# A change to a kernel

A Trainium2 kernel in raw Bass. Each change is traced through the code before it is run; then its result is given, and at the end why.

## The inputs

From the reference program:

~~~python
kernel_name = 'mk_vit_tower_d1_tok_img768_r4_be7ed4'
~~~

The reference program's inputs, by name, type and shape:

~~~text
x: float32 [64, 224, 224, 3]
L0_tok_W: float32 [768, 192]
L0_tok_b: float32 [192]
L0_attn_Wq: float32 [192, 192]
L0_attn_Wk: float32 [192, 192]
L0_attn_Wv: float32 [192, 192]
L0_attn_Wproj: float32 [192, 192]
L0_ffn_Wr: float32 [192, 8]
L0_ffn_w1: float32 [8, 192, 768]
L0_ffn_w3: float32 [8, 192, 768]
L0_ffn_w2: float32 [8, 768, 192]
L0_ffn_s1: float32 [192, 768]
L0_ffn_s3: float32 [192, 768]
L0_ffn_s2: float32 [768, 192]
~~~

## The kernel

This version passes the check below. Parts that the changes do not touch are left out, as marked.

~~~python
from contextlib import ExitStack
import numpy as np
import concourse.bass as bass
from concourse import mybir
ALU = mybir.AluOpType
ACT = mybir.ActivationFunctionType
AX = mybir.AxisListType
F32 = mybir.dt.float32
F16 = mybir.dt.float16
U32 = mybir.dt.uint32
I32 = mybir.dt.int32
B, GRID, PATCH = 64, 14, 16
S = GRID * GRID
N = B * S
D, NH, HD = 192, 12, 16
# ... lines 16 to 21 left out
E, INNER = 8, 768
MI = INNER // 128
CAP = -(-N * 2 * 5 // (E * 4))
SLOTS = E * CAP
# ... lines 26 to 31 left out
QK_SCALE = 2.0 ** 5
# ... lines 33 to 39 left out
HELD = 64
# ... lines 41 to 47 left out
QKS = 2 * NEAR
QKU = 2 * QKS
VECTOR_STEPS = 74
class Tally:
    def __init__(self):
        self.base, self.n = 0, 0
    def step(self, ins, sem):
        self.n += 1
        ins.then_inc(sem, 1)
# ... lines 57 to 60 left out
        self.start, self.per = self.base + self.n, per
# ... lines 62 to 69 left out
TURNS = {
    "pre": TOK,
    "pro": NEXT + TOK,
    "first": NEXT + TOK,
# ... lines 74 to 81 left out
PAIRS = 2 * NH // 2
# ... lines 83 to 86 left out
XT = 126
XR = CAP // 8 - 3 * XT
XU = 3 * XT + XR
XUNITS = E * CAP // XU
SPARE = XU
def fills(kind, u, pos):
    def jobs(kind, before=99):
# ... lines 94 to 102 left out
def parts_of(kind):
    return (kind in ("first", "mid", "late", "last"), kind in ("pro", "first", "mid", "late"),
            kind in ("mid", "late", "last", "end"), kind in ("pre", "pro", "first", "mid"))
def turns(eng, turn):
    turn("pre", -2, 0, 0)
    turn("pro", -1, 0, 1)
    turn("first", 0, 0, 0)
    with eng.Fori(0, (MIDS - 1) // 2) as j:
# ... lines 111 to 118 left out
def unit_rows(ap, u):
    return ap[bass.ds(u * UT, UT), :].rearrange("(t p) d -> p t d", p=TP)
def image_rows(ap, u, b):
    rows = ap[bass.ds(u * UT, UT), :].rearrange("(i r) d -> r i d", r=S)
# ... lines 123 to 127 left out
def columns(x2_t, at, n):
    return x2_t.rearrange("(k p) n -> p k n", k=2)[:, :, bass.ds(at, n)]
# ... lines 130 to 143 left out
def turned_columns(qk_t, at, rows):
    return qk_t[:, 0:NH * QKU].rearrange("p (g t) -> p g t", g=NH)[:, :, at:at + rows]
def turned_uses(kind, u, prior, slot, ahead):
    if kind in ("pro", "first"):
        return 1
    return prior + 2 if ahead else prior + 2 - slot
def attention(nc, dram):
    with ExitStack() as ctx:
        def sb(name, shape, dt=F32):
            return ctx.enter_context(nc.sbuf_tensor(name, shape, dt))
        def sem(name):
            return ctx.enter_context(nc.semaphore(name))
# ... lines 156 to 162 left out
        w_route = sb("w_route", [128, 2 * E])
# ... lines 164 to 189 left out
        logits = [sb(f"logits{s}", [E, UT]) for s in range(2)]
# ... lines 191 to 198 left out
        consts_in, zeroed, zero_set = sem("consts_in"), sem("zeroed"), sem("zero_set")
        patches_in = [sem(f"patches_in{s}") for s in range(2)]
        full = [sem(f"bank_full{b}") for b in range(NB)]
        free = [sem(f"bank_free{b}") for b in range(NB)]
        names = ("normed_ready roped scored copied_out gelued crossed multiplied_x inverted weighted floored attended "
                 "y_ready qk_rotated qk_hi spread_ready rstd_ready x2_ready vector_steps presets spacer biased h_kept x2t_spacer")
        (normed_ready, roped, scored, copied_out, gelued, crossed, multiplied_x, inverted, weighted, floored, attended,
         y_ready, qk_rotated, qk_hi, spread_ready, rstd_ready, x2_ready, vec, presets, spacer, biased, h_kept, x2t_spacer) = (
             map(sem, names.split()))
        rows_out = [sem(f"rows_out{s}") for s in range(2)]
        x2t_out = [sem(f"x2t_out{s}") for s in range(2)]
        logits_out = [sem(f"logits_out{s}") for s in range(2)]
        qk_turned = [[sem(f"qk_turned{i}{s}") for s in range(2)] for i in range(2)]
        held_in = [sem(f"held_in{s}") for s in range(2)]
# ... lines 213 to 216 left out
        def _(sp):
# ... lines 218 to 221 left out
            def turn(kind, u, prior, slot):
                prev = 1 - slot
                pairs, has_next, has_prev, has_tokens = parts_of(kind)
                if has_tokens and kind != "pre" and not (isinstance(u, int) and u >= UNITS - 3):
                    sp.wait_ge(normed_ready, 4 * u + 8)
                    sp.sem_inc(x2t_spacer, 1)
                    sp.dma_start(patches[prev][:, 0:KP * UT], dram["patches"][bass.ds((u + 3) * 128, 128), :])\
                      .then_inc(patches_in[prev], 16)
                if has_next:
                    if has_prev:
                        sp.wait_ge(attended, PAIRS * u)
                        sp.sem_inc(x2t_spacer, 1)
                    for pos in VV:
                        sp.wait_ge(free[pos % NB], fills(kind, u, pos))
                        sp.sem_inc(x2t_spacer, 1)
                    for b in range(2):
                        held = v_held[prev][HELD * b:HELD * b + HELD, :, b, :]
                        part = v[prev][0:HELD].rearrange("p (i b) h d -> p i b (h d)", b=2)[:, :, b, :]
                        sp.dma_start(held, part).then_inc(held_in[prev], 16)
                def turn_rotated(image):
                    sp.wait_ge(roped, 4 * u + 6 + 2 * image)
                    sp.sem_inc(x2t_spacer, 1)
# ... lines 244 to 247 left out
                if has_next:
                    if has_prev:
                        sp.wait_ge(scored, PAIRS * u)
                        sp.sem_inc(x2t_spacer, 1)
                    turn_rotated(0)
                if has_prev:
                    sp.wait_ge(x2_ready, 4 * u)
                    sp.sem_inc(x2t_spacer, 1)
# ... lines 256 to 260 left out
                if has_prev:
                    for pos in X2T:
                        sp.wait_ge(free[pos % NB], fills(kind, u, pos))
                        sp.sem_inc(x2t_spacer, 1)
# ... lines 265 to 268 left out
                    sp.sem_inc(x2t_spacer, 1)
                    sp.dma_start(dram["logits"][:, bass.ds((u - 1) * UT, UT)], logits[prev][:]).then_inc(logits_out[prev], 16)
# ... lines 271 to 276 left out
        def _(act):
# ... lines 278 to 282 left out
            def turn(kind, u, prior, slot):
# ... lines 284 to 288 left out
                def copy_scores(u, n, opens):
# ... lines 290 to 293 left out
                    nc.scalar.activation(x_pair[:, n % 4], score[n % 2][:, :, 0:PACKED], ACT.Copy,
                                         scale=QK_SCALE ** -2).then_inc(copied_out, 1)
                for n in range(PAIRS):
                    if pairs and n < PAIRS - 1:
                        copy_scores(u, n + 1, kind == "first" and n < 3)
                    if n == PAIRS - 1 and has_next:
                        copy_scores(u + 1, 0, kind == "pro")
                    if pairs:
                        pair = PAIRS * u + n
                        act.wait_ge(copied_out, pair + 1)
                        if kind != "first" or n >= 4:
                            act.wait_ge(attended, pair - 3)
                        nc.scalar.activation(weights[:, n % 4], x_pair[:, n % 4], ACT.Gelu, scale=SCORE_SCALE)\
# ... lines 307 to 350 left out
                    if n == 11 and has_prev:
                        act.wait_ge(logits_out[prev], 16 * prior + 16)
                        copy_out(ROUTE[0], logits[prev][:], E)
# ... lines 354 to 356 left out
        def _(dve):
# ... lines 358 to 362 left out
            for s in range(2):
                dve.sem_inc(rows_out[s], 64)
                dve.sem_inc(x2t_out[s], 16)
                dve.sem_inc(logits_out[s], 16)
# ... lines 367 to 383 left out
            def spread_of(which, src):
# ... lines 385 to 388 left out
                dve.sem_inc(spacer, 1)
# ... lines 390 to 423 left out
            def turn(kind, u, prior, slot):
# ... lines 425 to 429 left out
                for n in range(PAIRS):
                    if pairs:
                        pair = PAIRS * u + n
                        if n < PAIRS - 1:
                            if kind != "first" or n >= 1:
# ... lines 435 to 443 left out
                    if pairs:
                        dve.wait_ge(multiplied_x, pair + 1)
                        if kind != "first" or n >= 2:
# ... lines 447 to 456 left out
                    if n in (3, 4) and has_next:
# ... lines 458 to 474 left out
                        dve.sem_inc(qk_rotated, 2)
# ... lines 476 to 502 left out
            turn("first", 0, 0, 0)
            with dve.Fori(0, (MIDS - 1) // 2) as j:
# ... lines 505 to 510 left out
        def _(pool):
# ... lines 512 to 517 left out
            def cross(u, n, opens):
                pool.wait_ge(gelued, PAIRS * u + n + 1)
                if not opens:
                    pool.sem_inc(spacer, 1)
# ... lines 522 to 524 left out
            def turn(kind, u, prior, slot):
                pairs, has_next, has_prev, has_tokens = parts_of(kind)
                for n in range(PAIRS):
                    if pairs:
                        cross(u, n, kind == "first" and n == 0)
# ... lines 530 to 535 left out
        def _(pe):
# ... lines 537 to 542 left out
            def turn(kind, u, prior, slot):
# ... lines 544 to 553 left out
                def transposed(jobs, src):
                    for k, pos in enumerate(jobs):
                        out = room(pos)
                        for t, (at, rows) in enumerate(zip(TILE_AT, TILE_ROWS)):
                            last = nc.tensor.transpose(out[0:KD, at:at + rows], src[0:rows, t, k * KD:(k + 1) * KD],
                                                       ident[0:rows, 0:rows])
                        last.then_inc(full[pos % NB], 1)
                def product(out, lhs, t, rhs, width):
                    for k in range(2):
                        last = nc.tensor.matmul(out, wide(lhs, k, t), rhs[:, k, 0:width], start=(k == 0), stop=(k == 1))
                    return last
                def tokens(n):
                    pos, at = TOK[n // 2], n % 2 * D
                    out = room(pos) if n % 2 == 0 else bank[pos % NB]
                    for i in range(KP):
                        last = nc.tensor.matmul(out[:, at:at + D], wide(patches[slot], i, n), tok_w[:, i, :],
# ... lines 570 to 572 left out
                for n in range(PAIRS):
# ... lines 574 to 577 left out
                    if n == PAIRS - 1 and has_next:
                        pe.wait_ge(qk_turned[0][prev], 32 * turned_uses(kind, u, prior, slot, True))
                        scores("first" if kind == "pro" else "mid", u + 1, 0, qk_t[prev])
                    if pairs and n >= LAG:
                        if n == LAG:
                            pe.wait_ge(held_in[slot], 32 if kind == "first" else 32 * (prior + 1 - slot) + 32)
# ... lines 584 to 617 left out
                    if n == 9 and has_prev:
                        pe.wait_ge(x2_ready, 4 * u)
                        for pos, turn_part in zip(X2T, (turn_near, turn_far)):
                            out = room(pos)
                            for t, (at, rows) in enumerate(zip(TILE_AT, TILE_ROWS)):
                                last = turn_part(nc, out[:, at:at + rows], x2[prev][0:rows, t, :], ident[0:rows, 0:rows])
# ... lines 624 to 627 left out
                    if n == 11 and has_prev:
                        pos = X2T[0]
                        pe.wait_ge(free[pos % NB], fills(kind, u, pos))
                        out = room(ROUTE[0])[0:E, 0:UT]
# ... lines 632 to 635 left out
            def scores(kind, u, n, qk_t):
                image, at = n // (PAIRS // 2), 2 * (n % (PAIRS // 2))
                if kind != "first" or n >= 2:
                    pe.wait_ge(copied_out, PAIRS * u + n - 1)
                first = image * QKS
                for part in range(3):
                    for c, head in enumerate((at, at + 1)):
                        p = QW * (head % 2)
                        out = score[n % 2][:, c, :]
                        q = qk_t[p:p + QR, head // 2 * QKU + first:]
                        k = qk_t[p:p + QR, (NH // 2 + head // 2) * QKU + first:]
                        if part == 0:
                            nc.tensor.matmul(out[:, LAST:PACKED], k[:, 0:NEAR], q[:, 0:S], start=True, stop=True)
                        elif part == 1:
# ... lines 650 to 655 left out
            def attend(kind, u, n, v, held):
                image, at = n // (PAIRS // 2), 2 * (n % (PAIRS // 2))
                pe.wait_ge(floored, PAIRS * u + n + 1)
                if at == 0 and kind != "first":
                    pe.wait_ge(y_ready, 2 * u + image - 1)
                out = y_sum[image][:, 0:2 * NH * VW].rearrange("p (b h d) -> p b h d", b=2, d=VW)
                for c, head in enumerate((at, at + 1)):
# ... lines 663 to 672 left out
def routing(nc, dram, slot_of, entry, T):
    ROUNDS, TRIALS, CHUNKS = 15, 3, 128 // E
    CUT = N // CHUNKS // 8
    with ExitStack() as ctx:
        def sb(name, shape, dt=F32):
            return ctx.enter_context(nc.sbuf_tensor(name, shape, dt))
        def sem(name):
            return ctx.enter_context(nc.semaphore(name))
        full3 = [128, E, PER]
        probs, first, second, keep, key, scratch, running, carry = (
            sb(n, full3) for n in ("probs", "first_choice", "second_choice", "keep", "key", "scratch", "running", "carry"))
        top, norm, best, w1, w2 = (sb(n, [128, PER]) for n in ("top", "norm", "best", "w1", "w2"))
        before = sb("before", [128, 128])
        same = sb("same", [128, 128])
        same16 = sb("same16", [128, 128], F16)
        rank = sb("rank", [128, E])
        base = sb("base", [128, E])
        place = sb("place", [128, E])
# ... lines 691 to 694 left out
        levels = sb("levels", [128, E, 2], I32)
# ... lines 696 to 700 left out
        (logits_in, bits_in, consts_in, entry_in, shifted, powered, vec, keyed, keys_out, keys_in, compared, totalled,
         settled, level_out, levels_in, enlarged, ranked, summed, spacer) = map(sem, (
# ... lines 703 to 708 left out
        def _(sp):
# ... lines 710 to 718 left out
            load_weights(sp, dram, T, E)
# ... lines 720 to 723 left out
            sp.dma_start(levels[:], each.to_broadcast([128, E, 2])).then_inc(levels_in, 16)
# ... lines 725 to 732 left out
        def _(pool):
            n = 0
            pool.wait_ge(T.weights_hi, 3)
            for raw, hi, lo, last in lower_parts(T, 0):
# ... lines 737 to 741 left out
                if last:
                    pool.sem_inc(T.weights_lo, 1)
        @block.tensor
        def _(pe):
# ... lines 746 to 750 left out
            with pe.Fori(0, ROUNDS) as i:
# ... lines 752 to 757 left out
            for n in range(2):
                pe.wait_ge(ranked, n + 1)
                nc.tensor.matmul(offset[:, n, 0:E], before[:], running[:, :, PER - 1], start=True, stop=True).then_inc(summed, 1)
        @block.vector
        def _(dve):
# ... lines 763 to 803 left out
            choose(first, w1)
            step(nc.vector.scalar_tensor_tensor(probs[:], first[:], -2.0, probs[:], ALU.mult, ALU.add))
# ... lines 806 to 811 left out
            tt(key[:], first[:], per_token(w1), ALU.mult)
            tt(scratch[:], second[:], per_token(w2), ALU.mult)
            tt(key[:], key[:], scratch[:], ALU.add)
            tt(scratch[:], first[:], second[:], ALU.add)
# ... lines 816 to 823 left out
            with dve.Fori(0, ROUNDS) as i:
                chain.enter(i, 6)
                tt(trial[:], level[:, 0:1].to_broadcast([128, TRIALS]), bits[:, bass.ds(i * TRIALS, TRIALS)], ALU.bitwise_or)
# ... lines 827 to 832 left out
                dve.sem_inc(spacer, 1)
                for t in range(TRIALS):
                    step(nc.vector.copy_predicated(level[:, 0:1], enough[:, t:t + 1], trial[:, t:t + 1]))
                    if t < TRIALS - 1:
                        dve.sem_inc(spacer, 1)
# ... lines 838 to 848 left out
            tt(place[:], room, offset[:, 0, 0:E], ALU.subtract)
# ... lines 850 to 853 left out
            tt(place[:], base[:], offset[:, 1, 0:E], ALU.add)
# ... lines 855 to 857 left out
            for c, choice in enumerate((first, second)):
# ... lines 859 to 861 left out
TOKEN_SCALE, WEIGHT_SCALE, HIDDEN_SCALE = 2.0 ** 6, 2.0 ** 6, 2.0 ** 4
WHOLE = tuple((t * 128, 128) for t in range(ST // 128))
SHORT = tuple((t * 128, 128) for t in range(TAIL // 128))
ROUTED = tuple((t * XT, XT) for t in range(3)) + ((3 * XT, XR),)
assert TAIL == 256 and SHARED % 2 == 1 and XUNITS == 8 * E and ROUTED[-1][0] + XR == XU
# ... lines 867 to 871 left out
    def sb(name, shape, dt=F32):
        return ctx.enter_context(nc.sbuf_tensor(f"ffn_{name}", shape, dt))
# ... lines 874 to 883 left out
    def sb(name, shape, dt=F32):
        return ctx.enter_context(nc.sbuf_tensor(f"ffn_{name}", shape, dt))
# ... lines 886 to 891 left out
    T.gate, T.up, T.out = (
        [ctx.enter_context(nc.psum_tensor(f"ffn_{name}{b}", [128, 512], F32)) for b in range(2)]
        for name in ("gate", "up", "out"))
# ... lines 895 to 897 left out
def load_weights(sp, dram, T, e):
    for dst, src in zip(T.raw, ("w1", "w3", "w2")):
        sp.dma_start(dst[:], dram[src][bass.ds(e * 128, 128), :]).then_inc(T.raw_in, 16)
def weights_hi(nc, T, ws):
    for raw, hi in zip(T.raw, T.w_hi[ws]):
        nc.scalar.activation(hi[:], raw[:], ACT.Copy, scale=WEIGHT_SCALE).then_inc(T.weights_hi, 1)
def lower_parts(T, ws):
    near, far, whole = slice(0, INNER), slice(INNER, 2 * INNER), slice(0, MI * D)
    for n, parts in enumerate(((near, far), (near, far), (whole,))):
        for part in parts:
            yield T.raw[n][:, part], T.w_hi[ws][n][:, part], T.w_lo[ws][n][:, part], part is parts[-1]
def weights_lo(nc, T, ws):
    for raw, hi, lo, last in lower_parts(T, ws):
# ... lines 911 to 913 left out
def tokens_hi(nc, T, slot, near, far, n):
    nc.scalar.activation(T.near_hi[slot][:, 0:n], near, ACT.Copy, scale=TOKEN_SCALE).then_inc(T.tokens_hi, 1)
    nc.scalar.activation(T.far_again[slot][D - 128:128, 0:n], far[D - 128:128], ACT.Copy, scale=TOKEN_SCALE)
    nc.scalar.activation(T.far[slot][:, 0:n], far, ACT.Copy, scale=TOKEN_SCALE).then_inc(T.tokens_hi, 1)
def tokens_lo(nc, dve, T, g, slot, near, far, n):
    dve.wait_ge(T.tokens_hi, 2 * g + 2)
    nc.vector.scalar_tensor_tensor(T.near_lo[slot][:, 0:n], near, TOKEN_SCALE, T.near_hi[slot][:, 0:n],
                                   ALU.mult, ALU.subtract).then_inc(T.tokens_lo, 1)
    low = T.far[slot][D - 128:128, 0:n]
    nc.vector.scalar_tensor_tensor(low, far, TOKEN_SCALE, low, ALU.mult, ALU.subtract).then_inc(T.tokens_lo, 1)
def tensor_pair(nc, pe, T, g, slot, ws, n, pair):
    if pair == 0:
        pe.wait_ge(T.tokens_lo, 2 * g + 6)
    near_hi, near_lo, far, far_again = (x[slot][:, 0:n] for x in (T.near_hi, T.near_lo, T.far, T.far_again))
    top, low = slice(0, D - 128), slice(D - 128, 128)
    for m in (2 * pair, 2 * pair + 1):
        pe.wait_ge(T.multiplied, MI * g + m + 1)
        near = slice(m * 128, (m + 1) * 128)
        beyond = slice(INNER + m * 128, INNER + (m + 1) * 128)
        for out, hi, lo in ((T.gate[m % 2], T.w_hi[ws][0], T.w_lo[ws][0]), (T.up[m % 2], T.w_hi[ws][1], T.w_lo[ws][1])):
            out = out[:, 0:n]
            nc.tensor.matmul(out, hi[:, near], near_hi, start=True, stop=False)
            nc.tensor.matmul(out, hi[:, near], near_lo, start=False, stop=False)
            nc.tensor.matmul(out, lo[:, near], near_hi, start=False, stop=False)
            nc.tensor.matmul(out, hi[:, beyond], far, start=False, stop=False)
    for m in (2 * pair, 2 * pair + 1):
        beyond = slice(INNER + m * 128, INNER + (m + 1) * 128)
        nc.tensor.matmul(T.gate[m % 2][:, 0:n], T.w_lo[ws][0][top, beyond], far[top], start=False, stop=True)\
          .then_inc(T.gated, 1)
        nc.tensor.matmul(T.up[m % 2][:, 0:n], T.w_lo[ws][1][low, beyond], far_again[low], start=False, stop=True)\
          .then_inc(T.gated, 1)
def tensor_out(nc, pe, T, g, slot, ws, tiles, third):
    if third == 0:
        pe.wait_ge(T.lo_ready, MI * g + MI + 2)
    w_hi, w_lo = (w[ws][2][:].rearrange("p (m n) -> p m n", m=MI) for w in (T.w_hi, T.w_lo))
    per = len(tiles) // 2
    share = len(tiles) * MI // 3
    for k in range(third * share, (third + 1) * share):
        t, m = divmod(k, MI)
        n, c = divmod(t, per)
        if m == 0 and c == 0:
            pe.wait_ge(T.out_used, 2 * g + n + 1)
        at, rows = tiles[t]
        out = T.out[n][0:rows, c * D:(c + 1) * D]
        hi, lo = T.hidden_hi[slot][:, m, at:at + rows], T.hidden_lo[slot][:, m, at:at + rows]
        nc.tensor.matmul(out, hi, w_hi[:, m, :], start=(m == 0), stop=False)
        nc.tensor.matmul(out, hi, w_lo[:, m, :], start=False, stop=False)
        last = nc.tensor.matmul(out, lo, w_hi[:, m, :], start=False, stop=(m == MI - 1))
        if m == MI - 1 and c == per - 1:
            last.then_inc(T.out_full, 1)
def scalar_unit(nc, act, T, g, slot, n, split):
    def hi(m):
        act.wait_ge(T.multiplied, MI * g + m + 3)
        nc.scalar.copy(T.hidden_hi[slot][:, m, 0:n], T.hidden[:, m % 2, 0:n]).then_inc(T.hi_ready, 1)
    for m in range(MI):
        act.wait_ge(T.gated, 2 * (MI * g + m + 1))
        act.wait_ge(T.multiplied, MI * g + m + 1)
        nc.scalar.activation(T.silu[:, m % 2, 0:n], T.gate[m % 2][:, 0:n], ACT.Silu,
                             scale=1.0 / (TOKEN_SCALE * WEIGHT_SCALE)).then_inc(T.silued, 1)
        if m:
            hi(m - 1)
        if m == 3:
            split()
    hi(MI - 1)
def vector_unit(nc, dve, T, g, slot, n, split):
    def lo(m):
        dve.wait_ge(T.hi_ready, MI * g + m + 1)
        nc.vector.tensor_tensor(T.hidden_lo[slot][:, m, 0:n], T.hidden[:, m % 2, 0:n], T.hidden_hi[slot][:, m, 0:n],
                                ALU.subtract).then_inc(T.lo_ready, 1)
    for m in range(MI):
        dve.wait_ge(T.silued, MI * g + m + 1)
        dve.wait_ge(T.lo_ready, MI * g + m + 1)
        nc.vector.scalar_tensor_tensor(T.hidden[:, m % 2, 0:n], T.up[m % 2][:, 0:n],
                                       HIDDEN_SCALE / (TOKEN_SCALE * WEIGHT_SCALE), T.silu[:, m % 2, 0:n],
                                       ALU.mult, ALU.mult).then_inc(T.multiplied, 1)
        if m:
            lo(m - 1)
        if m == 3:
            split()
    lo(MI - 1)
def shared_units(eng, unit):
    unit(0, 0, 0, WHOLE)
    with eng.Fori(0, (SHARED - 3) // 2) as j:
        unit(2 * j + 1, j, 1, WHOLE)
        unit(2 * j + 2, j + 1, 0, WHOLE)
    unit(SHARED - 2, (SHARED - 3) // 2, 1, WHOLE)
# ... lines 1000 to 1014 stand in the diff
    expert(E - 1, 0)
def opening(e, i):
    return isinstance(e, int) and e == 0 and i == 0
def closing(e, i, last):
    return isinstance(e, int) and e == E - 1 and i >= last
def ffn(nc, dram, T, slot_of, entry):
    with ExitStack() as ctx:
        def sb(name, shape, dt=F32):
            return ctx.enter_context(nc.sbuf_tensor(name, shape, dt))
        def sem(name):
            return ctx.enter_context(nc.semaphore(name))
        ffn_units(ctx, nc, T)
        x_t = [sb(f"x_t{s}", [128, 2, ST]) for s in range(2)]
        base = [sb(f"base{s}", [128, 4, D]) for s in range(2)]
# ... lines 1029 to 1043 stand in the diff
        @block.sync
        def _(sp):
            sp.dma_start(ident[:], dram["ident"]).then_inc(ident_in, 16)
            def unit(g, half, slot, tiles):
                n = columns_of(tiles)
                sp.wait_ge(T.tokens_lo, 2 * g + 2)
                sp.sem_inc(load_spacer, 1)
                sp.dma_start(x_t[slot][:, :, 0:n], columns(dram["x2_t"], g * ST, n)).then_inc(xt_in[slot], 16)
                sp.wait_ge(T.out_used, 2 * g)
                sp.sem_inc(load_spacer, 1)
                sp.dma_start(base[slot][:, 0:len(tiles), :], shared_rows(dram["h2"], g, tiles))\
                  .then_inc(base_in[slot], 16)
                if isinstance(g, int) and g == 0:
# ... lines 1057 to 1083 stand in the diff
            for t in range(PER):
                for c in range(2):
                    n = 2 * t + c
                    if t:
                        pool.wait_ge(dispatched[c], 16 * t)
                        pool.sem_inc(spacer, 1)
                    nc.gpsimd.indirect_dma_start(
                        out=dram["table"][:, :],
# ... lines 1092 to 1137 stand in the diff
            pe.wait_ge(ident_in, 16)
            def turn(v, half, slot):
                pe.wait_ge(rows_in[slot], 64 * half + 64)
                for t, (at, height) in enumerate(ROUTED):
                    src = rows[slot][0:height, t, :]
                    eye = ident[0:height, 0:height]
                    turn_near(nc, turned[0][:, at:at + height], src, eye)
                    last = turn_far(nc, turned[1][:, at:at + height], src, eye)
                last.then_inc(turned_full, 1)
            def unit(g, half, slot, tiles):
                for part in range(3):
                    tensor_pair(nc, pe, T, g, slot, 0, columns_of(tiles), part)
                    if part == 0 and tiles is SHORT:
                        turn(0, 0, 0)
                    if not (isinstance(g, int) and g == 0):
                        tensor_out(nc, pe, T, g - 1, 1 - slot, 0, WHOLE, part)
            shared_units(pe, unit)
            def routed(e, ws, v, half, i):
                g = SHARED + v
                if i == 0:
                    pe.wait_ge(T.weights_lo, 3 * e + 6)
                for part in range(3):
                    tensor_pair(nc, pe, T, g, 1 - i % 2, ws, XU, part)
                    if part == 0 and not closing(e, i, 7):
                        turn(v + 1, half + i % 2, 1 - i % 2)
                    if opening(e, i):
                        tensor_out(nc, pe, T, g - 1, 0, 0, SHORT, part)
                    else:
                        tensor_out(nc, pe, T, g - 1, i % 2, 1 - ws if i == 0 else ws, ROUTED, part)
            expert_units(pe, routed)
            for part in range(3):
                tensor_out(nc, pe, T, SHARED + XUNITS - 1, 0, 0, ROUTED, part)
        @block.scalar
        def _(act):
            def store(g, slot, tiles):
                act.wait_ge(T.out_used, 2 * g + 4)
                act.dma_start(shared_rows(dram["out"], g, tiles), sums[slot][:, 0:len(tiles), :])\
                   .then_inc(sums_out[slot], 16)
            def split_shared(half, slot, n):
                act.wait_ge(xt_in[slot], 16 * half + 16)
                tokens_hi(nc, T, slot, x_t[slot][:, 0, 0:n], x_t[slot][:, 1, 0:n], n)
# ... lines 1179 to 1195 stand in the diff
                def split_next():
                    if tiles is SHORT:
                        split(0, 1)
                    elif isinstance(g, int) and g == SHARED - 2:
                        split_shared(half + 1, 0, TAIL)
                    else:
                        split_shared(half + slot, 1 - slot, ST)
                scalar_unit(nc, act, T, g, slot, columns_of(tiles), split_next)
                if not (isinstance(g, int) and g == 0):
                    store(g - 1, 1 - slot, WHOLE)
                if isinstance(g, int) and g == SHARED - 2:
                    act.wait_ge(T.raw_in, 96)
                    weights_hi(nc, T, 1)
            shared_units(act, unit)
            def routed(e, ws, v, half, i):
                g = SHARED + v
                def split_next():
                    if not closing(e, i, 7):
                        split(v + 1, i % 2)
                scalar_unit(nc, act, T, g, 1 - i % 2, XU, split_next)
                if i == 1 and not closing(e, i, 0):
                    act.wait_ge(T.raw_in, 48 * e + 144)
                    weights_hi(nc, T, 1 - ws)
# ... lines 1219 to 1227 stand in the diff
        def _(dve):
            for primed in (T.multiplied, T.lo_ready, T.out_used):
                dve.sem_inc(primed, 2)
            dve.sem_inc(T.tokens_lo, 4)
            for s in range(2):
                dve.sem_inc(sums_out[s], 16)
            def split_shared(g, slot, n):
                tokens_lo(nc, dve, T, g, slot, x_t[slot][:, 0, 0:n], x_t[slot][D - 128:128, 1, 0:n], n)
            def split(v, slot):
                tokens_lo(nc, dve, T, SHARED + v, slot, turned[0][:, 0:XU], turned[1][D - 128:128, 0:XU], XU)
            def add(g, half, slot, tiles):
                dve.wait_ge(base_in[slot], 16 * half + 16)
                dve.wait_ge(sums_out[slot], 16 * half + 16)
                per = len(tiles) // 2
                for n in range(2):
                    dve.wait_ge(T.out_full, 2 * g + n + 1)
                    nc.vector.scalar_tensor_tensor(
                        sums[slot][:, per * n:per * n + per, :],
                        T.out[n][:, 0:per * D].rearrange("p (t d) -> p t d", t=per),
                        1.0 / (HIDDEN_SCALE * WEIGHT_SCALE), base[slot][:, per * n:per * n + per, :],
                        ALU.mult, ALU.add).then_inc(T.out_used, 1)
            split_shared(0, 0, ST)
            def unit(g, half, slot, tiles):
                def split_next():
                    if tiles is SHORT:
                        split(0, 1)
                    elif isinstance(g, int) and g == SHARED - 2:
                        split_shared(g + 1, 0, TAIL)
                    else:
                        split_shared(g + 1, 1 - slot, ST)
                vector_unit(nc, dve, T, g, slot, columns_of(tiles), split_next)
                if not (isinstance(g, int) and g == 0):
                    add(g - 1, half - (1 - slot), 1 - slot, WHOLE)
                if isinstance(g, int) and g == SHARED - 2:
                    dve.wait_ge(T.weights_hi, 6)
                    weights_lo(nc, T, 1)
            shared_units(dve, unit)
            def routed(e, ws, v, half, i):
                g = SHARED + v
                def split_next():
                    if not closing(e, i, 7):
                        split(v + 1, i % 2)
                vector_unit(nc, dve, T, g, 1 - i % 2, XU, split_next)
                if i == 1 and not closing(e, i, 0):
                    dve.wait_ge(T.weights_hi, 3 * e + 9)
                    weights_lo(nc, T, 1 - ws)
                if opening(e, i):
                    add(g - 1, SHARED // 2, 0, SHORT)
            expert_units(dve, routed)
def build(nc, dram):
    with (nc.sbuf_tensor("slot_of", [128, PER * 2], U32) as slot_of,
          nc.sbuf_tensor("entry", [128, PER * 2 * 2], U32) as entry):
        attention(nc, dram)
        with ExitStack() as ctx:
            T = ffn_weights(ctx, nc)
            routing(nc, dram, slot_of, entry, T)
            ffn(nc, dram, T, slot_of, entry)
def rope_table():
    half = HD // 2
    freq = (np.float32(1.0) / np.power(np.float32(10000.0), np.arange(half, dtype=np.float32) / np.float32(half)))
    angle = np.arange(2 * NEAR, dtype=np.float32)[:, None] * freq.astype(np.float32)[None, :]
    table = np.stack([np.cos(angle), np.sin(angle)], 1).astype(np.float32) * np.float32(QK_SCALE)
    return np.ascontiguousarray(table.reshape(2, NEAR, 2, half).transpose(1, 0, 2, 3).reshape(NEAR, -1))
def causal_mask():
    last = np.arange(128)[:, None] <= HELD + np.arange(LAST)[None, :]
    near = np.arange(128)[:, None] <= np.arange(NEAR)[None, :]
    near[HELD:, 0:HELD] = near[0:HELD, 0:HELD]
    return np.concatenate([last, near], 1).astype(np.float32)
def halves(w):
    return np.ascontiguousarray(w.reshape(2, KD, -1).transpose(1, 0, 2).reshape(KD, -1))
def near_far(w):
    return np.concatenate([w[:128], np.concatenate([w[128:], w[128:]])], 1)
def inner_rows(w):
    return np.ascontiguousarray(w.reshape(MI, 128, D).transpose(1, 0, 2).reshape(128, -1))
def layout(x, L0_tok_W, L0_tok_b, L0_attn_Wq, L0_attn_Wk, L0_attn_Wv, L0_attn_Wproj, L0_ffn_Wr, L0_ffn_w1, L0_ffn_w3,
           L0_ffn_w2, L0_ffn_s1, L0_ffn_s3, L0_ffn_s2):
    p = x.reshape(UNITS, 2, GRID, PATCH, GRID, PATCH * 3).transpose(0, 3, 5, 1, 2, 4).reshape(UNITS, KP, 128, UT)
    split = np.arange(D).reshape(NH, HD // 2, 2).transpose(0, 2, 1).reshape(-1)
    entry = np.zeros((128, PER, 2, 2), np.uint32)
    entry[..., 0] = np.arange(N).reshape(128, PER)[:, :, None]
    empty = np.zeros((XUNITS + 2, XU, 2), np.uint32)
    empty[..., 0] = N + np.arange(XU)
    qkv = np.concatenate([L0_attn_Wq.T[:, split], L0_attn_Wk.T[:, split], L0_attn_Wv.T], 1)
    return {
# ... lines 1312 to 1321 left out
        "same": np.kron(np.eye(E, dtype=np.float32), np.ones((128 // E, 128 // E), np.float32)),
        "rank": np.tile(np.arange(E, 0, -1, dtype=np.float32), (128, 1)),
        "entry": entry.reshape(128, -1),
        "empty_table": empty.reshape(XUNITS + 2, -1),
        "base": np.tile(np.arange(E, dtype=np.float32) * CAP - SLOTS - 1, (128, 1)),
# ... lines 1327 to 1331 left out
def kernel(**inputs):
# ... lines 1333 to 1338 left out
    for n, shape, dt in (("h2", (N, D), F32), ("x2", (N + SPARE, D), F32), ("x2_t", (2 * 128, N), F32),
                         ("table", ((XUNITS + 2) * XU, 2), U32), ("logits", (E, N), F32), ("keys", (E, N), F32),
# ... lines 1341 to 1346 left out
~~~

## The check

Each version is built for the chip and then run in the instruction-level simulator with its race detector on. The run must end, and the outputs must be finite and agree with the reference within bounds. A version can fail by a data race, a semaphore race, a deadlock, NaN or inf, wrong values, a read of memory that it has not written, or a refusal by the build. The simulator fills memory that was never written with NaN and refuses most reads of bytes that still belong to an earlier tile. The race detector takes semaphore waits and drains, with what follows from them, as order. Queue order serves between TensorE's matmuls and transposes, except in the row-tile case below; on another engine it does not order a compute instruction's write after an earlier compute instruction's read, whatever the distance. It also counts as data races, when nothing orders them, two engines on one PSUM bank and 32-partition quadrant, reads included; two matmuls from different row tiles of one tiling mode into one bank and quadrant; and two Pool instructions in which different Q7 cores both read or both write the same 16 partitions, the cores being counted from each operand's start partition. A wait on an engine's compute instruction covers its earlier compute instructions. Most reads of SBUF or PSUM bytes last written under another tensor's name are refused, padding included.

## Change 1, to the kernel above

~~~diff
--- before.py
+++ after.py
@@ -1000,15 +1000,9 @@
     unit(SHARED - 1, (SHARED - 1) // 2, 0, SHORT)
 def expert_units(eng, unit):
     def expert(e, ws):
-        for i in (0, 1):
-            unit(e, ws, 8 * e + i, 4 * e, i)
-        with eng.Fori(1, 3) as j:
-            unit(e, ws, 8 * e + 2 * j, 4 * e + j, 2)
-            unit(e, ws, 8 * e + 2 * j + 1, 4 * e + j, 3)
-        for i in (6, 7):
-            unit(e, ws, 8 * e + i, 4 * e + 3, i)
-    for i in range(8):
-        unit(0, 1, i, i // 2, i)
+        for i in range(8):
+            unit(e, ws, 8 * e + i, 4 * e + i // 2, i)
+    expert(0, 1)
     with eng.Fori(0, (E - 2) // 2) as pair:
         expert(2 * pair + 1, 0)
         expert(2 * pair + 2, 1)
@@ -1029,15 +1023,14 @@
         sums = [sb(f"sums{s}", [128, 4, D]) for s in range(2)]
         rows = [sb(f"tokens{s}", [128, 4, D]) for s in range(2)]
         done = [sb(f"done{s}", [128, 4, D]) for s in range(2)]
-        ids = [sb(f"ids{s}", [128, 4, 2], U32) for s in range(2)]
-        kept = [sb(f"kept{s}", [128, 4, 2], U32) for s in range(2)]
+        ids = [sb(f"ids{i}", [128, 4, 2], U32) for i in range(8)]
         ident = sb("ident2", [128, 128])
         turned = [ctx.enter_context(nc.psum_tensor(f"turned{k}", [128, 512], F32)) for k in range(2)]
-        xt_in, base_in, sums_out, dispatched, ids_in, rows_in, scattered = (
+        xt_in, base_in, sums_out, dispatched, rows_in, scattered = (
             [sem(f"{n}{s}") for s in range(2)] for n in (
-                "xt_in", "base_in", "sums_out", "dispatched", "ids_in", "rows_in", "scattered"))
-        ident_in, turned_full, ids_kept, spacer, load_spacer = map(sem, (
-            "ident_in", "turned_full", "ids_kept", "pool_spacer", "load_spacer"))
+                "xt_in", "base_in", "sums_out", "dispatched", "rows_in", "scattered"))
+        ids_in = [sem(f"ids_in{i}") for i in range(8)]
+        ident_in, turned_full, spacer, load_spacer = map(sem, ("ident_in", "turned_full", "pool_spacer", "load_spacer"))
         block = ctx.enter_context(nc.Block())
         def shared_rows(ap, g, tiles):
             return ap[bass.ds(g * ST, columns_of(tiles)), :].rearrange("(t p) d -> p t d", p=128)
@@ -1057,27 +1050,26 @@
                     sp.wait_ge(T.weights_lo, 3)
                     load_weights(sp, dram, T, 0)
             shared_units(sp, unit)
-            def load_ids(v, slot):
+            def load_ids(v, i):
                 for at, width in ((0, 3), (3, 1)):
                     part = dram["table"][bass.ds(v * XU + at * XT, width * (XT if at == 0 else XR)), :]
                     height = XT if at == 0 else XR
-                    sp.dma_start(ids[slot][0:height, at:at + width, :], part.rearrange("(p t) c -> p t c", t=width))\
-                      .then_inc(ids_in[slot], 16)
+                    sp.dma_start(ids[i][0:height, at:at + width, :], part.rearrange("(p t) c -> p t c", t=width))\
+                      .then_inc(ids_in[i], 16)
             for s in range(2):
                 sp.wait_ge(dispatched[s], 16 * PER)
-            for s in range(2):
-                load_ids(s, s)
+            for i in range(4):
+                load_ids(i, i)
             def routed(e, ws, v, half, i):
                 if i == 0 and not closing(e, i, 0):
                     sp.wait_ge(T.weights_lo, 3 * e + 6)
                     sp.sem_inc(load_spacer, 1)
                     load_weights(sp, dram, T, e + 1)
-                if not closing(e, i, 6):
-                    sp.wait_ge(rows_in[i % 2], 64 * half + 64)
-                    sp.sem_inc(load_spacer, 1)
-                    sp.wait_ge(ids_kept, v + 1)
-                    sp.sem_inc(load_spacer, 1)
-                    load_ids(v + 2, i % 2)
+                if not closing(e, i, 4):
+                    if not (opening(e, 0) and i < 4):
+                        sp.wait_ge(scattered[i % 2], 64 * half - 64)
+                        sp.sem_inc(load_spacer, 1)
+                    load_ids(v + 4, (i + 4) % 8)
             expert_units(sp, routed)
         @block.gpsimd
         def _(pool):
@@ -1092,46 +1084,45 @@
                         out_offset=bass.IndirectOffsetOnAxis(ap=slot_of[:, n:n + 1], axis=0),
                         in_=entry[:, 2 * n:2 * n + 2], in_offset=None, bounds_check=SLOTS - 1, oob_is_err=False)\
                       .then_inc(dispatched[c], 16)
-            def gather(v, half, slot):
-                pool.wait_ge(ids_in[slot], 32 * half + 32)
+            def gather(uses, i):
+                slot = i % 2
+                pool.wait_ge(ids_in[i], 32 * uses + 32)
                 pool.sem_inc(spacer, 1)
                 for t, (_, height) in enumerate(ROUTED):
                     nc.gpsimd.indirect_dma_start(
                         out=rows[slot][0:height, t, :], out_offset=None, in_=dram["x2"][:, :],
-                        in_offset=bass.IndirectOffsetOnAxis(ap=ids[slot][0:height, t, 0:1], axis=0),
+                        in_offset=bass.IndirectOffsetOnAxis(ap=ids[i][0:height, t, 0:1], axis=0),
                         bounds_check=N + SPARE - 1, oob_is_err=False).then_inc(rows_in[slot], 16)
-            def scatter(v, slot):
+            def scatter(v, i):
+                slot = i % 2
                 pool.wait_ge(T.out_used, 2 * (SHARED + v) + 4)
                 pool.sem_inc(spacer, 1)
                 for t, (_, height) in enumerate(ROUTED):
                     nc.gpsimd.indirect_dma_start(
                         out=dram["out"][:, :],
-                        out_offset=bass.IndirectOffsetOnAxis(ap=kept[slot][0:height, t, 0:1], axis=0),
+                        out_offset=bass.IndirectOffsetOnAxis(ap=ids[i][0:height, t, 0:1], axis=0),
                         in_=done[slot][0:height, t, :], in_offset=None, bounds_check=N + SPARE - 1, oob_is_err=True,
                         compute_op=ALU.add).then_inc(scattered[slot], 16)
             for s in range(2):
-                gather(s, 0, s)
+                gather(0, s)
             def routed(e, ws, v, half, i):
-                slot = i % 2
-                if not (opening(e, 0) and i < 2):
-                    pool.wait_ge(scattered[slot], 64 * half)
-                    pool.sem_inc(spacer, 1)
-                nc.gpsimd.tensor_copy(kept[slot][0:XT, 0:3], ids[slot][0:XT, 0:3])
-                nc.gpsimd.tensor_copy(kept[slot][0:XR, 3], ids[slot][0:XR, 3]).then_inc(ids_kept, 1)
                 if not closing(e, i, 6):
                     pool.wait_ge(turned_full, v + 1)
                     pool.sem_inc(spacer, 1)
-                    gather(v + 2, half + 1, slot)
+                    gather(e if i < 6 else e + 1, (i + 2) % 8)
                 if opening(e, 0) and i == 1:
                     for s in range(2):
                         pool.wait_ge(sums_out[s], 16 * (SHARED // 2 + 2 - s))
                         pool.sem_inc(spacer, 1)
                 if not opening(e, i):
-                    scatter(v - 1, 1 - slot)
+                    if not (opening(e, 0) and i < 2):
+                        pool.wait_ge(scattered[i % 2], 64 * half)
+                        pool.sem_inc(spacer, 1)
+                    scatter(v - 1, (i - 1) % 8)
             expert_units(pool, routed)
             pool.wait_ge(scattered[0], 64 * XUNITS // 2)
             pool.sem_inc(spacer, 1)
-            scatter(XUNITS - 1, 1)
+            scatter(XUNITS - 1, 7)
             pool.wait_ge(scattered[1], 64 * XUNITS // 2)
         @block.tensor
         def _(pe):
@@ -1179,17 +1170,18 @@
             def split(v, slot):
                 act.wait_ge(turned_full, v + 1)
                 tokens_hi(nc, T, slot, turned[0][:, 0:XU], turned[1][:, 0:XU], XU)
-            def put(v, half, slot, first):
+            def put(v, half, uses, i, first):
+                slot = i % 2
                 if not first:
                     act.wait_ge(scattered[slot], 64 * half)
-                act.wait_ge(ids_kept, v + 1)
+                act.wait_ge(ids_in[i], 32 * uses + 32)
                 g = SHARED + v
                 for n in range(2):
                     act.wait_ge(T.out_full, 2 * g + n + 1)
                     for c, (_, height) in enumerate(ROUTED[2 * n:2 * n + 2]):
                         t = 2 * n + c
                         last = nc.scalar.activation(done[slot][0:height, t, :], T.out[n][0:height, c * D:(c + 1) * D],
-                                                    ACT.Copy, scale=kept[slot][0:height, t, 1:2].bitcast(F32))
+                                                    ACT.Copy, scale=ids[i][0:height, t, 1:2].bitcast(F32))
                     last.then_inc(T.out_used, 1)
             split_shared(0, 0, ST)
             def unit(g, half, slot, tiles):
@@ -1219,9 +1211,9 @@
                 if opening(e, i):
                     store(g - 1, 0, SHORT)
                 else:
-                    put(v - 1, half - (1 - i % 2), 1 - i % 2, opening(e, 0) and i in (1, 2))
+                    put(v - 1, half - (1 - i % 2), e if i else e - 1, (i - 1) % 8, opening(e, 0) and i in (1, 2))
             expert_units(act, routed)
-            put(XUNITS - 1, XUNITS // 2 - 1, 1, False)
+            put(XUNITS - 1, XUNITS // 2 - 1, E - 1, 7, False)
             for s in range(2):
                 act.wait_ge(sums_out[s], 16 * (SHARED // 2 + 2 - s))
         @block.vector
~~~

### Trace

**1. The hunks in order.**
- `expert_units`: the inner `Fori(1, 3)` goes. Every expert becomes eight unrolled units with real `i` 0..7, and the opening is `expert(0, 1)`.
- Declarations: `ids` grows from 2 to 8 tensors. `kept` and `ids_kept` go. `ids_in` becomes 8 semaphores.
- SP: `load_ids(v, i)` loads ahead by 4 instead of 2. Its waits on `rows_in` and `ids_kept` are replaced by one on `scattered`.
- Pool: `gather(uses, i)` and `scatter(v, i)` use `ids[i]`. The two `tensor_copy` go, and the wait on `scattered` moves after the gather.
- ACT: `put` gains `uses` and `i`, waits on `ids_in[i]`, and scales by `ids[i]`. The final calls use slot 7.

**2. Unit numbering.** Old: `unit(e, ws, 8*e+2*j, 4*e+j, 2)` for j = 1, 2, so v = 8e+2..8e+5. New: `8*e+i`, `4*e+i//2`, with i = 2..5 giving half 4e+1, 4e+1, 4e+2, 4e+2. These are the same numbers. Other users of `i` test, among others, `i % 2`, `i == 0`, `i == 1`, `closing(e, i, 0)`, `closing(e, i, 7)` and `opening(e, i)`. An `i` of 4 or 5 instead of 2 or 3 keeps its parity and hits none of the equality tests. `expert(0, 1)` passes `e = 0`, `ws = 1` as the old opening did. `opening(e, 0) and i in (1, 2)` is true only for integer e = 0.

**3. Space and shapes.** Each `ids` tensor is 4·2·4 = 32 bytes a partition. Eight instead of four is 128 bytes more, which is small. CAP = ceil(12544·10/32) = 3920, CAP//8 = 490, XR = 490−378 = 112. Reads are `[0:126, t]` for t < 3 and `[0:112, 3]`. `load_ids` writes exactly `[0:126, 0:3]` and `[0:112, 3:4]` under the same names. No read touches the unwritten rest.

**4. Semaphore count.** Six `ids_in` are added and one `ids_kept` is removed. The FFN part holds a few dozen against the 256 in the Trainium skill's overview. The names `ids_in0`..`ids_in7` are distinct.

**5. Which load fills which slot?** The prologue loads v = 0..3 into slots 0..3. Unit v then does `load_ids(v + 4, (i + 4) % 8)`:
- e=0, i=0: v=4 into slot 4. i=3: v=7 into slot 7. i=4: v=8 into slot 0.
- e=3, i=2: unit 26 loads v=30 into slot 6.
- e=7, i=3: unit 59 loads v=63 into slot 7. i ≥ 4 is skipped by `closing(e, i, 4)`.

All 64 units are loaded once, and slot i holds v = 8e+i on use e.

**6. Do the `uses` values agree?** Each load adds 16+16 = 32. `gather(e if i < 6 else e + 1, (i + 2) % 8)`: unit 8e+5 gathers v=8e+7 with use e, wait 32e+32. Unit 8e+6 gathers v=8e+8, slot 0, use e+1. Prologue `gather(0, s)` waits 32. In ACT, at i=0, `put` takes v−1 = 8e−1, slot 7, use e−1. At i=3 it takes slot 2, use e. The last `put(..., E - 1, 7, False)` waits 256 on slot 7, which has had eight loads. At e=0, i=0 `store` runs instead, so `uses = -1` is never formed. All agree.

**7. Can a load overwrite `ids` still in use?** Unit v writes the slot of v−4. SP waits `scattered[i % 2] >= 64 * half - 64`. For v=8, half=4: 192 on parity 0 means units 0, 2, 4 are scattered, and the slot written (4) belonged to unit 4. For v=4, half=2: 64 means unit 0, slot 0. For v=59, half=29: 1792 = 28 units of parity 1, the last being 55, which owned slot 7.

Readers of the old contents are:
- the scatter itself, whose completion is the wait;
- ACT's `scale=ids[i]...`, which precedes the `out_used` that `scatter` waits for, its later increment covering the earlier activations on ACT;
- the gather, whose `rows_in` PE waited for before `turned_full`, ahead of the products that lead to `out_full`, `out_used` and the scatter.

All three are ordered before the new load. The earlier load is ordered too, by the pool's wait on `ids_in`.

**8. Skipped waits at the opening.** `opening(e, 0) and i < 4` writes slots 4..7 for the first time. The skipped threshold would be −64 or 0. Those loads follow the waits `dispatched[s] >= 16 * PER`, so the table is complete.

**9. Can different increments meet the `scattered` wait?** A scatter is four DMAs of 16. The Trainium skill's DMA page warns that two DMAs in flight on one semaphore make partial counts meaningless. The suspicion is that scatters of v−4 and v−2 share a semaphore. At unit u, pool waits `scattered[i % 2] >= 64 * half`, which is unit u−2 complete, and then issues scatter(u−1). So scatter(2) at u=3 follows 64 on parity 1 (unit 1), and scatter(1) followed 64 on parity 0 (unit 0). Only one scatter is in flight at a time. The multiple 64k is reached only by all four of scatter k, with none of the next issued. The same chain keeps the accumulates into `out` serial from one scatter to the next, as the DMA page requires of accumulating DMAs on the same bytes.

**10. `ids_in` in the same light.** The next load of a slot is issued after scatter of its previous user, which follows both the pool's and ACT's waits on that value. No later increment can fill an earlier count.

**11. Moved pool wait.** `gather(v + 2)` now runs before unit v−2's scatter is known complete. It writes `rows[slot]`, reads `x2` and `ids[(i+2)%8]`; the scatter reads `done` and `ids[(i-2)%8]` and adds into `out`. These are disjoint. `rows[slot]` is free because `turned_full >= v + 1` means turn(v) has read it. ACT still waits `scattered[slot] >= 64 * half` before overwriting `done[slot]`. At i=1 of the opening, `sums_out` is still waited on before scatter(0), so plain stores come first. The final scatter waits for 2048 on parity 0, and the last wait takes 2048 on parity 1.

**12. Removed copies.** `kept` existed so `ids` could be reloaded early. Now scatter reads `ids[(i-1)%8]`, loaded under that name and waited for by pool at its gather. Slot 7 at i=0 holds v−1, since it is reloaded only at unit v+2 (i+4 ≡ 7 gives i=3 of the expert, unit 8e+3), after scatter(8e−1). ACT's operand is a `[P, 1]` fp32 view by `bitcast`, as before from `kept`, which is legal in SBUF.

**13. A cycle?** SP at unit v needs scatter(v−4). Pool at unit v needs ids of v+2, loaded at SP's unit v−2 after scatter(v−6), issued by pool at unit v−5. ACT's split(v+1) needs turn(v+1), which needs gather(v+1), issued by pool at unit v−1 ahead of scatter(v−2). Its ids came at SP unit v−3 after scatter(v−7). Every edge points backwards.

At i=0 SP also waits `weights_lo >= 3e+6`, met by DVE at i=1 of expert e−1 (or in the shared part for e=0). That needs `raw_in` from SP's load at i=0 of e−1, which is earlier. Raw reuse rests on that same wait, so SP running further ahead does not endanger `T.raw`.

**14. Spacers.** SP's wait is followed by `sem_inc(load_spacer, 1)` before its DMA. Each pool wait in `routed`, `gather` and `scatter` has its `spacer` before the next one or the DMA. ACT keeps the same number of waits as before in `put`.

**15. Weighing.** The paired loop body grows to 16 unrolled units, and register use in the builder is the remaining unknown; nothing printed turns it into a refusal. The riskiest new access is SP's reload of `ids[(i + 4) % 8]`, closed by `sp.wait_ge(scattered[i % 2], 64 * half - 64)` together with the serial scatters. No fault was found, so the forecast is that it passes.

Verdict before the run: it passes the check (chance of passing: 88 in 100).

### Result

The version passed the check. It also gave the right result on a Trainium2 chip.

## Why change 1 passed

A near version failed with a data race:

~~~text
RaceCondition: Single-core race (core 0)
READ(out_rows) without proper synchronization with prior op WRITE(out_rows) that updates scattered0 to 704, but this READ only waited on scattered0 >= 640. Both are SDMA packets (numbered per (queue, engine) ring, over the whole run, in the order their producers registered them): prior is packet #375 on SWDGE queue 0 (qPoolDynamic) engine 9; current is packet #383 on SWDGE queue 0 (qPoolDynamic) engine 9: same ring (engine 9), but no packet from #375 up to (not including) #383 carries DMB, and a bit on the later packet itself orders nothing before it. Remedy: DMB on the earlier packet (or one  [cut]
[cut]
~~~

From that version to this one:

~~~diff
--- before.py
+++ after.py
@@ -1116,4 +1116,7 @@
                         pool.sem_inc(spacer, 1)
                 if not opening(e, i):
+                    if not (opening(e, 0) and i < 2):
+                        pool.wait_ge(scattered[i % 2], 64 * half)
+                        pool.sem_inc(spacer, 1)
                     scatter(v - 1, (i - 1) % 8)
             expert_units(pool, routed)
~~~

The order that could most easily have broken is that of the accumulating scatters into `dram["out"]`. They alternate between `scattered[0]` and `scattered[1]`, and the change moves the Pool wait on them. The line that keeps them serial is `pool.wait_ge(scattered[i % 2], 64 * half)` before `scatter(v - 1, (i - 1) % 8)`.

The near version lacks exactly that wait. Its message names a write that brings `scattered0` to 704 = 64·11, the scatter of unit 20, and a read of `out_rows` ordered only after 640. The reader is likely the accumulate of unit 21. Its `out_used` wait covers ACT's `put` for unit 20, which waited for 640 on that semaphore, so of the units on `scattered0` only those up to 18 are covered.

With the line, Pool at unit 22 has half = 11, waits for 704, and only then issues scatter(21). The message finds no barrier between the two packets on one ring. The Trainium skill's DMA page gives the rule: an accumulate must wait for the semaphore of an earlier DMA that accesses the same bytes, and the same queue does not order them.

The same wait leaves one scatter in flight at a time. SP's `64 * half - 64` does not depend on it: ACT's `put` for unit v waits for the full count of scatter(v−2) before the `out_used` that scatter(v) waits for, so two scatters on one semaphore never overlap, and the count means that unit v−4 is done before its `ids` slot is reloaded. This version passed on the simulator and the chip; the near version on a chip is not run.

The trace in hindsight. The forecast was right. Step 9 decided it: it derives from the added wait that scatter(u−1) follows scatter(u−2) and cites the accumulate rule, which is what the near message shows.

Step 12 is false where it says "it is reloaded only at unit v+2". With v = 8e and i = 3 the reload is at unit 8e+3 = v+3, as its own bracket says; the conclusion stands.

Step 15 names SP's reload as the riskiest access, though it does credit "the serial scatters". Its open doubt about registers in the 16-unit loop body is settled by the pass.

To carry over. When a wait between accumulating scatters into one DRAM tensor that can touch the same rows is moved, and they alternate between two semaphores, check that each scatter still waits for the full count of the one just before it, which sits on the other semaphore.
